# A change to a kernel

A Trainium2 kernel in Tile for eight cores. Each change is traced through the code before it is run; then its result is given, and at the end why.

## The inputs

From the reference program:

~~~python
kernel_name = 'mk_flamingo_gated_d1_seqx_r4_a2100c'
~~~

The reference program's inputs, by name, type and shape, before any split over the cores:

~~~text
x: bfloat16 [32, 128, 512]
ctx_512: bfloat16 [32, 128, 128]
g_xattn: bfloat16 [1]
g_ffn: bfloat16 [1]
L0_ffn_Wr: bfloat16 [512, 7]
L0_ffn_br: bfloat16 [7]
L0_ffn_gate_bias: bfloat16 [7]
L0_ffn_Wup: bfloat16 [7, 512, 512]
L0_ffn_bup: bfloat16 [7, 512]
L0_ffn_Wgate: bfloat16 [7, 512, 512]
L0_ffn_bgate: bfloat16 [7, 512]
L0_ffn_Wdown: bfloat16 [7, 512, 512]
L0_ffn_bdown: bfloat16 [7, 512]
L0_ffn_Wsu: bfloat16 [512, 512]
L0_ffn_bsu: bfloat16 [512]
L0_ffn_Wsg: bfloat16 [512, 512]
L0_ffn_bsg: bfloat16 [512]
L0_ffn_Wsd: bfloat16 [512, 512]
L0_ffn_bsd: bfloat16 [512]
~~~

## The kernel

This version passes the check below.

~~~python
from contextlib import ExitStack
import concourse.bass as bass
import concourse.tile as tile
from concourse import dve_ops, mybir
from concourse.libnrt import PhysicalAddress, logical_to_physical_core_id
from concourse.replica_groups import get_dma_mask_from_physical
F32 = mybir.dt.float32
BF16 = mybir.dt.bfloat16
I32 = mybir.dt.int32
U32 = mybir.dt.uint32
U16 = mybir.dt.uint16
ACTF = mybir.ActivationFunctionType
ALU = mybir.AluOpType
AX = mybir.AxisListType
NB = 4
E = 7
def input_shard_spec():
    ax = ("core_a", "core_b", "hbm")
    return {"x": (ax, None, None), "ctx_512": (ax, None, None)}
KLIM = 200.0
def rsqrt(nc, pool, var, n, tag, res):
    v = pool.tile([128, n], F32, name=f"rs_v{tag}")
    y = pool.tile([128, n], F32, name=f"rs_y{tag}")
    t = pool.tile([128, n], F32, name=f"rs_t{tag}")
    res.append(y)
    nc.vector.tensor_scalar(out=v[:], in0=var, scalar1=1e-5, scalar2=None, op0=ALU.add)
    yield
    nc.vector.tensor_scalar(
        out=y[:].bitcast(I32), in0=v[:].bitcast(I32), scalar1=1, scalar2=None, op0=ALU.logical_shift_right
    )
    yield
    nc.vector.tensor_scalar(
        out=y[:].bitcast(I32), in0=y[:].bitcast(I32), scalar1=-1.0, scalar2=float(0x5F3759DF), op0=ALU.mult, op1=ALU.add
    )
    for _ in range(2):
        yield
        nc.vector.tensor_tensor(out=t[:], in0=y[:], in1=y[:], op=ALU.mult)
        yield
        nc.vector.scalar_tensor_tensor(out=t[:], in0=t[:], scalar=-0.5, in1=v[:], op0=ALU.mult, op1=ALU.mult)
        yield
        nc.vector.scalar_tensor_tensor(out=y[:], in0=t[:], scalar=1.5, in1=y[:], op0=ALU.add, op1=ALU.mult)
    yield
def drain(*gens):
    gens = list(gens)
    while gens:
        for g in list(gens):
            if next(g, gens) is gens:
                gens.remove(g)
def kernel(tc: tile.TileContext, ins: dict, outs: list) -> None:
    nc = tc.nc
    x, ctx = ins["x"], ins["ctx_512"]
    out = outs[0]
    with ExitStack() as st:
        const = st.enter_context(tc.tile_pool(name="const", bufs=1))
        wpool = st.enter_context(tc.tile_pool(name="w", bufs=1))
        small = st.enter_context(tc.tile_pool(name="small", bufs=2))
        psp = st.enter_context(tc.tile_pool(name="psp", bufs=1, space=bass.MemoryType.PSUM))
        work = st.enter_context(tc.tile_pool(name="work", bufs=2))
        def pt(shape, dt, name):
            return psp.tile(shape, dt, name=name, tag="pt", bufs=2)
        def pbig(shape, name):
            return psp.tile(shape, F32, name=name, tag="big", bufs=2)
        def pacc(name):
            return psp.tile([128, 2, 512], F32, name=name, tag="acc", bufs=1)
        call = const.tile([128, NB, 128], BF16, name="call")
        nc.sync.dma_start(out=call[:], in_=ctx[:, :, :].rearrange("b t d -> t b d"))
        xs = []
        for b in range(NB):
            xt = const.tile([128, 512], BF16, name=f"x{b}")
            (nc.scalar if b % 2 == 0 else nc.sync).dma_start(out=xt[:], in_=x[b])
            xs.append(xt)
        gts = const.tile([128, 2], BF16, name="gts")
        rb = const.tile([128, 2, 8], BF16, name="rb")
        nc.gpsimd.memset(rb[:], -1.0e30)
        wr = const.tile([128, 4, 8], BF16, name="wr")
        bst = const.tile([64, 128], BF16, name="bst")
        bdn = const.tile([16, 512], BF16, name="bdn")
        nc.gpsimd.memset(wr[:], 0.0)
        nc.gpsimd.memset(bdn[:], 0.0)
        nc.sync.dma_start(out=gts[:, 0:1], in_=ins["g_xattn"][:].partition_broadcast(128))
        nc.sync.dma_start(out=gts[:, 1:2], in_=ins["g_ffn"][:].partition_broadcast(128))
        nc.sync.dma_start(out=wr[:, :, 0:E], in_=ins["L0_ffn_Wr"][:, :].rearrange("(k p) e -> p k e", p=128))
        nc.sync.dma_start(out=rb[:, 0, 0:E], in_=ins["L0_ffn_br"][:].partition_broadcast(128))
        nc.sync.dma_start(out=rb[:, 1, 0:E], in_=ins["L0_ffn_gate_bias"][:].partition_broadcast(128))
        W = {}
        def load_w(key, ap):
            t = wpool.tile([128, 4, 512], BF16, name=f"w_{key[0]}_{key[1]}")
            nc.sync.dma_start(out=t[:], in_=ap.rearrange("(k p) n -> p k n", p=128))
            W[key] = t
        load_w(("u", 7), ins["L0_ffn_Wsu"][:, :])
        load_w(("g", 7), ins["L0_ffn_Wsg"][:, :])
        load_w(("d", 7), ins["L0_ffn_Wsd"][:, :])
        for e in range(E):
            load_w(("u", e), ins["L0_ffn_Wup"][e])
            load_w(("g", e), ins["L0_ffn_Wgate"][e])
            load_w(("d", e), ins["L0_ffn_Wdown"][e])
        onesb = const.tile([128, 256], BF16, name="onesb")
        nc.vector.memset(onesb[:], 1.0)
        ident = const.tile([128, 128], BF16, name="ident")
        nc.gpsimd.affine_select(
            out=ident[:], in_=onesb[:, 0:128], pattern=[[-1, 128]], compare_op=ALU.is_equal, fill=0.0, base=0,
            channel_multiplier=1)
        xnp, cp, vvs = [], [], []
        for b in range(NB):
            t = const.tile([128, 8, 32], BF16, name=f"cp{b}")
            nc.gpsimd.memset(t[:], 1.0)
            nc.gpsimd.tensor_copy(t[:, :, 0:16], call[:, b, :].rearrange("p (k d) -> p k d", d=16))
            cp.append(t)
            t = const.tile([128, 2, 4, 4, 32], BF16, name=f"xnp{b}")
            (nc.vector if b < 2 else nc.gpsimd).memset(t[:], 0.0)
            xnp.append(t)
        tg = const.tile([128, 2], F32, name="tg")
        for b in range(NB):
            vvs.append(const.tile([128, 8, 17], BF16, name=f"vv{b}"))
            nc.gpsimd.memset(vvs[b][:], 1.0)
        def make_vv(b):
            nc.gpsimd.tensor_scalar(
                out=vvs[b][:, :, 0:16], in0=call[:, b, :].rearrange("p (k d) -> p k d", d=16), scalar1=tg[:, 0:1],
                scalar2=None, op0=ALU.mult)
        nc.scalar.dma_start(out=bst[0:28, :], in_=ins["L0_ffn_bup"][:, :].rearrange("e (k p) -> (e k) p", p=128))
        nc.scalar.dma_start(out=bst[28:32, :], in_=ins["L0_ffn_bsu"][:].rearrange("(k p) -> k p", p=128))
        nc.scalar.dma_start(out=bst[32:60, :], in_=ins["L0_ffn_bgate"][:, :].rearrange("e (k p) -> (e k) p", p=128))
        nc.scalar.dma_start(out=bst[60:64, :], in_=ins["L0_ffn_bsg"][:].rearrange("(k p) -> k p", p=128))
        nc.scalar.dma_start(out=bdn[0:7, :], in_=ins["L0_ffn_bdown"][:, :])
        nc.scalar.dma_start(out=bdn[7:8, :], in_=ins["L0_ffn_bsd"][:].rearrange("(o h) -> o h", o=1))
        ub = const.tile([128, 128], BF16, name="ub")
        bT = const.tile([128, 64], F32, name="bT")
        sel = const.tile([16, E, 128], BF16, name="sel")
        ggs = [const.tile([128, 4, 256], BF16, name=f"gg{i}") for i in range(3)]
        x1s = [const.tile([128, 2, 512], F32, name=f"x1_{g}") for g in range(2)]
        xns = [const.tile([128, 2, 512], BF16, name=f"xn_{g}") for g in range(2)]
        xTs = [const.tile([128, 4, 256], BF16, name=f"xT{g}") for g in range(2)]
        posm = [const.tile([128, 2, 8], F32, name=f"posm{g}") for g in range(2)]
        wpb = [const.tile([128, 2, 16], BF16, name=f"wpb{g}") for g in range(2)]
        wpT = [const.tile([16, 2, 128], BF16, name=f"wpT{g}") for g in range(2)]
        cnts = [const.tile([128, 8, 2], I32, name=f"cnt{g}") for g in range(2)]
        dummy = const.tile([128, 1], F32, name="dummy")
        iota8 = const.tile([128, 8], I32, name="iota8")
        iota256 = const.tile([128, 256], BF16, name="iota256")
        slot = const.tile([128, 2], F32, name="slot")
        def pool_constants():
            for t, pat, cm in ((iota8, [[1, 8]], 0), (iota256, [[1, 256]], 0), (slot, [[128, 2]], 1)):
                nc.gpsimd.iota(t[:], pattern=pat, base=0, channel_multiplier=cm, allow_small_or_imprecise_dtypes=True)
            nc.gpsimd.affine_select(
                out=ub[:], in_=onesb[:, 0:128], pattern=[[1, 128]], compare_op=ALU.is_gt, fill=0.0, base=0,
                channel_multiplier=-1)
            nc.gpsimd.affine_select(
                out=ub[:], in_=ub[:], pattern=[[1, 128]], compare_op=ALU.not_equal, fill=-1024.0, base=0,
                channel_multiplier=-1)
            for g in range(2):
                nc.gpsimd.memset(wpb[g][:, :, 7:8], 1.0)
            nc.gpsimd.memset(sel[:], 1.0)
            nc.gpsimd.affine_select(
                out=sel[:], in_=sel[:], pattern=[[-1, E], [0, 128]], compare_op=ALU.is_equal, fill=0.0, base=-8,
                channel_multiplier=1)
            for t in ggs:
                nc.gpsimd.memset(t[:], 0.0)
        mvs = {}
        rs = {}
        def bn(b, pool, tag=""):
            bs = small.tile([128, 6], F32, name="bs", bufs=4)
            nc.vector.bn_stats(bs[:], xs[b][:])
            return bs
        def aggr(b, bs, mv):
            nc.vector.bn_aggr(mv[:, b % mv.shape[1], :], bs[:])
        def ln1(b, dst, mv, r, ss=(0, 1)):
            k = b % mv.shape[1]
            for s in ss:
                nc.vector.tensor_scalar(
                    out=dst[:, s, :, :, 0:16].rearrange("p g k d -> p k g d"),
                    in0=xs[b][:, s * 256 : s * 256 + 256].rearrange("p (k g d) -> p k g d", g=4, d=16),
                    scalar1=mv[:, k, 0:1], scalar2=r[:, k : k + 1], op0=ALU.subtract, op1=ALU.mult,
                )
        kTs = [const.tile([128, 2, 128], BF16, name=f"kT{b}") for b in range(NB)]
        qTs = [const.tile([128, 2, 4, 128], BF16, name=f"qT{b}") for b in range(NB)]
        def k_pe(b):
            pk = pt([128, 2, 128], BF16, "pk")
            for s in range(2):
                nc.tensor.transpose(pk[:, s, :], cp[b][:, s * 4 : s * 4 + 4, :].rearrange("p k d -> p (k d)"), ident[:])
            return pk
        def q_pe(b, xq):
            pq = pt([128, 2, 4, 128], BF16, "pq")
            for s in range(2):
                for g in range(4):
                    nc.tensor.transpose(pq[:, s, g, :], xq[:, s, g].rearrange("p k d -> p (k d)"), ident[:])
            return pq
        def slow_maxima():
            xq = work.tile([128, 2, 4, 4, 32], BF16, name="xq", tag="P")
            nc.vector.memset(xq[:], 0.0)
            mv = small.tile([128, NB, 2], F32, name="mvs")
            for b in range(NB):
                aggr(b, bn(b, small), mv)
            r = []
            drain(rsqrt(nc, small, mv[:, :, 1], NB, "s", r))
            for b in range(NB):
                ln1(b, xq, mv, r[0])
                pk = k_pe(b)
                nc.vector.tensor_copy(kTs[b][:], pk[:])
                pq = q_pe(b, xq)
                nc.vector.tensor_copy(qTs[b][:], pq[:])
                for s in range(2):
                    mneg = small.tile([128, 4, 4], F32, name="mneg")
                    for j in range(4):
                        ps = pt([128, 4, 128], F32, "ps")
                        for g in range(4):
                            nc.tensor.matmul(
                                ps[:, g, :], lhsT=qTs[b][32 * j : 32 * j + 16, s, g, :],
                                rhs=kTs[b][32 * j : 32 * j + 16, s, :], start=True, stop=True)
                        nc.vector.tensor_reduce(out=mneg[:, :, j], in_=ps[:], axis=AX.X, op=ALU.max)
                    nc.vector.tensor_scalar(
                        out=xnp[b][:, s, :, :, 16], in0=mneg[:], scalar1=-1.0, scalar2=None, op0=ALU.mult)
        Ps = [None] * NB
        def score(b, q):
            s, jp = q // 2, q % 2
            if q == 0:
                Ps[b] = work.tile([128, 8, 512], BF16, name="P", tag="P")
            sc = pbig([128, 2, 512], "sc")
            for jj in range(2):
                j = jp * 2 + jj
                nc.tensor.matmul(
                    sc[:, jj, :], lhsT=kTs[b][32 * j : 32 * j + 17, s, :],
                    rhs=qTs[b][32 * j : 32 * j + 17, s].rearrange("p g t -> p (g t)"), start=True, stop=True,
                )
            k0 = s * 4 + jp * 2
            nc.scalar.activation(Ps[b][:, k0 : k0 + 2, :], sc[:], ACTF.Exp, scale=0.25)
        pos_ = {}
        def values(b):
            pa = pacc("po")
            pos_[b] = po = pa[:, :, 0:272].rearrange("p f (h d) -> p f h d", d=17)
            for k in range(8):
                for g in range(4):
                    nc.tensor.matmul(
                        po[:, k // 4, (k % 4) * 4 + g, :], lhsT=Ps[b][:, k, g * 128 : (g + 1) * 128],
                        rhs=vvs[b][:, k, :], start=True, stop=True,
                    )
        aos = {}
        def g_norm(b):
            po = pos_[b]
            rec = small.tile([128, 2, 16], F32, name="rec")
            nc.vector.reciprocal(rec[:], po[:, :, :, 16])
            yield
            aos[b] = ao = work.tile([128, 512], F32, name="ao")
            nc.vector.tensor_tensor(
                out=ao[:].rearrange("p (f h d) -> p f h d", f=2, d=16),
                in0=po[:, :, :, 0:16], in1=rec[:].unsqueeze(3).to_broadcast([128, 2, 16, 16]), op=ALU.mult,
            )
            yield
        def g_ln2(b, lag=0):
            g, t = b // 2, b % 2
            x1, xT, xn2 = x1s[g][:, t, :], xTs[g], xns[g][:, t, :]
            (nc.gpsimd if b > 1 else nc.vector).tensor_tensor(out=x1, in0=aos[b][:], in1=xs[b][:], op=ALU.add)
            for _ in range(1 + lag):
                yield
            mv2 = small.tile([128, 2], F32, name="mv2")
            bs2 = small.tile([128, 6], F32, name="bs2")
            nc.vector.bn_stats(bs2[:], x1)
            yield
            nc.vector.bn_aggr(mv2[:], bs2[:])
            yield
            r = []
            yield from rsqrt(nc, small, mv2[:, 1:2], 1, "b", r)
            nc.vector.tensor_scalar(
                out=xn2, in0=x1, scalar1=mv2[:, 0:1], scalar2=r[0][:], op0=ALU.subtract, op1=ALU.mult)
            for _ in range(1 + lag):
                yield
            px = pt([128, 4, 128], BF16, "px")
            for k in range(4):
                nc.tensor.transpose(px[:, k, :], xn2[:, k * 128 : (k + 1) * 128], ident[:])
            for _ in range(1 + lag):
                yield
            nc.vector.tensor_copy(xT[:, :, t * 128 : (t + 1) * 128], px[:])
            for _ in range(1 + lag):
                yield
        def g_router(g, lag=0):
            xT = xTs[g]
            pg = pt([128, 2, 8], F32, "pg")
            for t in range(2):
                for k in range(4):
                    nc.tensor.matmul(
                        pg[:, t, :], lhsT=xT[:, k, t * 128 : (t + 1) * 128], rhs=wr[:, k, :],
                        start=(k == 0), stop=(k == 3),
                    )
            for _ in range(1 + lag):
                yield
            gate = small.tile([128, 2, 8], F32, name="gate")
            bg = small.tile([128, 2, 8], F32, name="bg")
            nc.vector.tensor_tensor(
                out=gate[:], in0=pg[:], in1=rb[:, 0:1, :].to_broadcast([128, 2, 8]), op=ALU.add)
            yield
            nc.vector.tensor_tensor(
                out=bg[:], in0=gate[:], in1=rb[:, 1:2, :].to_broadcast([128, 2, 8]), op=ALU.add)
            yield
            mx = small.tile([128, 2, 8], F32, name="mx")
            mi = small.tile([128, 2, 8], U32, name="mi")
            for t in range(2):
                nc.vector.max(out=mx[:, t, :], in_=bg[:, t, :])
            yield
            for t in range(2):
                nc.vector.max_index(out=mi[:, t, :], in_max=mx[:, t, :], in_values=bg[:, t, :])
            yield
            oh = small.tile([128, 2, 2, 8], F32, name="oh")
            nc.vector.tensor_tensor(
                out=oh[:], in0=iota8[:].unsqueeze(1).unsqueeze(1).to_broadcast([128, 2, 2, 8]),
                in1=mi[:, :, 0:2].bitcast(I32).unsqueeze(3).to_broadcast([128, 2, 2, 8]), op=ALU.is_equal,
            )
            yield
            M = small.tile([128, 2, 8], BF16, name="M")
            nc.vector.tensor_tensor(out=M[:], in0=oh[:, :, 0, :], in1=oh[:, :, 1, :], op=ALU.add)
            Mh = small.tile([128, 2, 8], F32, name="Mh")
            yield
            nc.vector.tensor_scalar(out=Mh[:], in0=M[:], scalar1=0.5, scalar2=None, op0=ALU.mult)
            for _ in range(lag):
                yield
            pp = pt([128, 3, 8], F32, "pp")
            nc.tensor.matmul(pp[:, 0, :], lhsT=ub[:], rhs=M[:, 0, :], start=True, stop=True)
            nc.tensor.matmul(pp[:, 1, :], lhsT=ub[:], rhs=M[:, 1, :], start=True, stop=False)
            nc.tensor.matmul(pp[:, 1, :], lhsT=onesb[:, 0:128], rhs=M[:, 0, :], start=False, stop=True)
            nc.tensor.matmul(pp[:, 2, :], lhsT=onesb[:, 0:128], rhs=M[:, 0, :], start=True, stop=False)
            nc.tensor.matmul(pp[:, 2, :], lhsT=onesb[:, 0:128], rhs=M[:, 1, :], start=False, stop=True)
            yield
            mg = small.tile([128, 2, 8], F32, name="mg")
            nc.vector.tensor_tensor(out=mg[:], in0=Mh[:], in1=gate[:], op=ALU.mult)
            yield
            gs = small.tile([128, 2], F32, name="gs")
            nc.vector.tensor_reduce(out=gs[:], in_=mg[:], axis=AX.X, op=ALU.add)
            for _ in range(1 + lag):
                yield
            nc.vector.tensor_scalar(out=posm[g][:], in0=pp[:, 0:2, :], scalar1=1024.0, scalar2=None, op0=ALU.add)
            z = small.tile([128, 2, 8], F32, name="z")
            nc.vector.tensor_tensor(
                out=z[:], in0=gate[:], in1=gs[:].unsqueeze(2).to_broadcast([128, 2, 8]), op=ALU.subtract)
            for _ in range(lag):
                yield
            nc.scalar.activation(z[:], z[:], ACTF.Tanh)
            yield
            nc.vector.tensor_scalar(
                out=wpb[g][:, :, 8:16], in0=pp[:, 0:2, :], scalar1=1024.0, scalar2=None, op0=ALU.add)
            nc.vector.tensor_scalar(out=cnts[g][:, :, 0], in0=pp[:, 2, :], scalar1=1.0, scalar2=None, op0=ALU.max)
            bigc = small.tile([128, 8], F32, name="bigc")
            nc.vector.tensor_scalar(
                out=bigc[:], in0=pp[:, 2, :], scalar1=128.5, scalar2=511.0, op0=ALU.is_gt, op1=ALU.mult)
            for _ in range(1 + lag):
                yield
            nc.vector.tensor_scalar(out=cnts[g][:, :, 1], in0=bigc[:], scalar1=1.0, scalar2=None, op0=ALU.add)
            nc.vector.scalar_tensor_tensor(
                out=wpb[g][:, :, 0:7], in0=z[:, :, 0:7], scalar=1.0, in1=Mh[:, :, 0:7], op0=ALU.add, op1=ALU.mult)
            for _ in range(1 + lag):
                yield
            pw = pt([16, 2, 128], BF16, "pw")
            for t in range(2):
                nc.tensor.transpose(pw[:, t, :], wpb[g][:, t, :], ident[:])
            for _ in range(1 + lag):
                yield
            nc.vector.tensor_copy(wpT[g][:], pw[:])
            yield
        regs = {}
        def load_regs(i, g, e):
            why = "a count of 256 tokens, at least 1, and one of two constants"
            for eng, nm in ((nc.tensor, "pe"), (nc.scalar, "act"), (nc.vector, "dve")):
                _, (n, n2) = nc.values_load_multi_w_load_instructions(
                    cnts[g][0:1, e, :], engines=[eng.engine], min_val=1, max_val=512,
                    skip_runtime_bounds_check_because=why)
                r = [eng.shape_register((i % 8) * 4 + k) for k in range(3)]
                eng.move_shape(r, [[(1, n)], [(1, n2)], [(1, n), (256, 4)]])
                regs[nm, g, e], regs[nm + "2", g, e], regs[nm + "4", g, e] = r
        def dyn(ap, key, g, e):
            return ap if e == 7 else ap.shape_from_register(regs[key, g, e])
        state = {}
        background = []
        def bg(n=1):
            for _ in range(n):
                if background and next(background[0], background) is background:
                    background.pop(0)
        def stage_d(i, g, e):
            while g and background:
                bg()
            s = state[i] = {}
            if e == 7:
                s["x"] = xTs[g]
                return
            load_regs(i, g, e)
            S = work.tile([128, 2, 256], BF16, name="S", bufs=3)
            for t in range(2):
                nc.gpsimd.tensor_scalar(
                    out=S[:, t, :], in0=iota256[:], scalar1=posm[g][:, t, e : e + 1], scalar2=None, op0=ALU.is_equal)
            ps = pt([128, 512], F32, "pst")
            nc.tensor.matmul(
                ps[:, 0:256], lhsT=sel[:, e, :], rhs=wpT[g][:].rearrange("p t c -> p (t c)"), start=True, stop=True)
            for c in range(2):
                for t in range(2):
                    nc.tensor.matmul(
                        ps[:, 256 + c : 257 + c], lhsT=S[:, t, c * 128 : (c + 1) * 128], rhs=wpb[g][:, t, e : e + 1],
                        start=(t == 0), stop=(t == 1))
            ST = work.tile([128, 2, 256], BF16, name="ST", bufs=5)
            for c in range(2):
                nc.vector.tensor_scalar(
                    out=ST[:, c, :], in0=ps[:, 0:256], scalar1=slot[:, c : c + 1], scalar2=None, op0=ALU.is_equal)
                bg()
            pr = small.tile([128, 2], F32, name="pr", bufs=6)
            nc.vector.tensor_copy(pr[:], ps[:, 256:258])
            px = pbig([128, 4, 256], "pxg")
            for m in range(4):
                for t in range(2):
                    nc.tensor.matmul(
                        dyn(px[:, m, :], "pe", g, e), lhsT=xns[g][:, t, m * 128 : (m + 1) * 128],
                        rhs=dyn(S[:, t, :], "pe", g, e), start=(t == 0), stop=(t == 1))
            xg = work.tile([128, 4, 256], BF16, name="xg", bufs=3)
            nc.vector.tensor_copy(dyn(xg[:], "dve4", g, e), dyn(px[:], "dve4", g, e))
            bg()
            s["x"], s["ST"], s["pr"] = xg, ST, pr
        def ffn_up(i, g, e, kind, src):
            p = pbig([128, 4, 256], "p" + kind)
            for m in range(4):
                for k in range(4):
                    nc.tensor.matmul(
                        dyn(p[:, m, :], "pe", g, e), lhsT=W[kind, e][:, k, m * 128 : (m + 1) * 128],
                        rhs=dyn(src[:, k, :], "pe", g, e), start=(k == 0), stop=(k == 3))
            return p
        def stage_u(i, g, e):
            s = state[i]
            p = ffn_up(i, g, e, "u", s["x"])
            s["u"] = work.tile([128, 4, 256], BF16, name="u", bufs=3)
            for m in range(4):
                nc.vector.tensor_scalar(
                    out=dyn(s["u"][:, m, :], "dve", g, e), in0=dyn(p[:, m, :], "dve", g, e),
                    scalar1=bT[:, e * 4 + m : e * 4 + m + 1], scalar2=None, op0=ALU.add)
                bg()
        def stage_g(i, g, e):
            s = state[i]
            p = ffn_up(i, g, e, "g", s["u"])
            sg = work.tile([128, 4, 256], BF16, name="sg")
            for m in range(4):
                nc.scalar.activation(
                    dyn(sg[:, m, :], "act", g, e), dyn(p[:, m, :], "act", g, e), ACTF.Silu,
                    bias=bT[:, 32 + e * 4 + m : 33 + e * 4 + m])
            s["sg"] = sg
        def stage_m(i, g, e):
            s = state[i]
            sg = s["sg"]
            s["gg"] = gg = ggs[i % 3]
            for m in range(4):
                if e == 7:
                    nc.vector.tensor_tensor(out=gg[:, m, :], in0=sg[:, m, :], in1=s["u"][:, m, :], op=ALU.mult)
                else:
                    nc.vector.custom_op(
                        dve_ops.TENSOR_TENSOR_REDUCE, out=dyn(gg[:, m, :], "dve", g, e),
                        in0=dyn(sg[:, m, :], "dve", g, e), in1=dyn(s["u"][:, m, :], "dve", g, e), s0=0.0, s1=1.0)
                bg()
        def first(g):
            if g in accs:
                return False
            accs[g] = pacc(f"acc{g}")
            return True
        accs = {}
        def stage_dn(i, g, e):
            s = state[i]
            gg = s["gg"]
            if e == 7:
                st0 = first(g)
                for t in range(2):
                    for k in range(4):
                        nc.tensor.matmul(
                            accs[g][:, t, :], lhsT=gg[:, k, t * 128 : (t + 1) * 128], rhs=W["d", 7][:, k, :],
                            start=st0 and k == 0, stop=False)
                    nc.tensor.matmul(accs[g][:, t, :], lhsT=wpT[g][:, t, :], rhs=bdn[:], start=False, stop=False)
                return
            y = work.tile([128, 2, 512], BF16, name="y", bufs=3)
            for c in range(2):
                py = pt([128, 512], F32, "py")
                for k in range(4):
                    o, w = py[:], W["d", e][:, k, :]
                    if c:
                        o, w = o.shape_from_register(regs["pe2", g, e]), w.shape_from_register(regs["pe2", g, e])
                    nc.tensor.matmul(
                        o, lhsT=gg[:, k, c * 128 : (c + 1) * 128], rhs=w, start=(k == 0), stop=(k == 3))
                if c == 0:
                    nc.scalar.mul(y[:, 0, :], py[:], s["pr"][:, 0:1])
                else:
                    r = regs["act2", g, e]
                    nc.scalar.activation(
                        y[:, 1, :].shape_from_register(r), py[:].shape_from_register(r), ACTF.Identity, scale=s["pr"][:, 1:2])
            s["y"] = y
        def stage_c(i, g, e, last, cc):
            s = state[i]
            if e == 7:
                return
            st0 = first(g)
            for t in range(2):
                for c in range(2):
                    o, w = accs[g][:, t, :], s["y"][:, c, :]
                    if c:
                        o, w = o.shape_from_register(regs["pe2", g, e]), w.shape_from_register(regs["pe2", g, e])
                    nc.tensor.matmul(
                        o, lhsT=s["ST"][:, c, t * 128 : (t + 1) * 128], rhs=w, start=st0 and c == 0,
                        stop=last and c == 1)
                if last:
                    finish_tile(g, t, cc)
        every = nc.dram_tensor("every", [2, 2, 7, 128, 512], BF16)
        o4 = out[:, :, :].rearrange("(r g b) t h -> g b r t h", g=2, b=2)
        ET = mybir.EngineType
        def finish_tile(g, t, cc):
            res = work.tile([128, 512], BF16, name="res")
            nc.vector.scalar_tensor_tensor(
                out=res[:], in0=accs[g][:, t, :], scalar=tg[:, 1:2], in1=x1s[g][:, t, :], op0=ALU.mult, op1=ALU.add)
            ev = every[g, t]
            recv = cc.sems[2 * g + t]
            for arm in tc.SwitchCoreId([ET.Pool, ET.SP], n=256):
                rank = arm.logical % 8
                base = arm.logical - rank
                if rank:
                    phys = logical_to_physical_core_id(base, arm.node_id_4)
                    pa = PhysicalAddress.from_phys(phys, node_id=arm.node_id_4)
                    mask = get_dma_mask_from_physical(arm.pa.phys, phys)
                    cc.remote_dma(
                        ev[rank - 1], res[:], remote_sem=recv, pid=pa.pnc, routing_id=pa.rid, dma_engine_mask=mask)
                else:
                    if g == 0 and t == 0:
                        cc.wait_entry_barrier(synchronizes=[every[:, :, :, :, :]])
                    n = 0
                    for r in range(1, 8):
                        sp = logical_to_physical_core_id(base + r, arm.node_id_4)
                        n += bin(get_dma_mask_from_physical(sp, arm.pa.phys)).count("1")
                    nc.sync.dma_start(out=o4[g, t, 0], in_=res[:])
                    cc.wait_inc(recv, n, acquire=[ev])
                    nc.sync.dma_start(out=o4[g, t, 1:8], in_=ev)
        jobs = [(0, 7)] + [(0, e) for e in range(E)] + [(1, 0), (1, 7)] + [(1, e) for e in range(1, E)]
        N = len(jobs)
        def step(i):
            if i < N:
                stage_g(i, *jobs[i])
            if i - 1 < N:
                stage_dn(i - 1, *jobs[i - 1])
            if i < N:
                stage_m(i, *jobs[i])
            if i + 1 < N:
                stage_u(i + 1, *jobs[i + 1])
            j = i - 2
            if j >= 0:
                g, e = jobs[j]
                stage_c(j, g, e, j + 1 == N or jobs[j + 1][0] != g, cc)
            if i + 2 < N:
                stage_d(i + 2, *jobs[i + 2])
        def attention_phase():
            nc.scalar.activation(dummy[:], onesb[:, 0:1], ACTF.Exp)
            mvA = const.tile([128, 2, 2], F32, name="mvA")
            mvB = const.tile([128, 2, 2], F32, name="mvB")
            ksq = work.tile([128, NB * 128], F32, name="ksq", tag="P")
            nc.scalar.activation(ksq[:], call[:].rearrange("p b d -> p (b d)"), ACTF.Square)
            nc.scalar.activation(tg[:], gts[:], ACTF.Tanh)
            bs0 = bn(0, small)
            kn = const.tile([128, 32], F32, name="kn")
            nc.vector.tensor_reduce(out=kn[:], in_=ksq[:].rearrange("p (k d) -> p k d", d=16), axis=AX.X, op=ALU.add)
            aggr(0, bs0, mvA)
            kok = const.tile([128, 32], BF16, name="kok")
            nc.vector.tensor_scalar(out=kok[:], in0=kn[:], scalar1=KLIM, scalar2=None, op0=ALU.is_le)
            bs1 = bn(1, small)
            pf = pt([128, 32], F32, "pf")
            nc.tensor.matmul(pf[:], lhsT=onesb[:, 0:128], rhs=kok[:], start=True, stop=True)
            kmin = const.tile([128, 1], F32, name="kmin")
            nc.vector.tensor_reduce(out=kmin[:], in_=pf[:], axis=AX.X, op=ALU.min)
            aggr(1, bs1, mvA)
            kflag = const.tile([128, 1], I32, name="kflag")
            nc.vector.tensor_scalar(out=kflag[:], in0=kmin[:], scalar1=127.5, scalar2=None, op0=ALU.is_lt)
            flag = nc.values_load(
                kflag[0:1, 0:1], engines=[ET.PE, ET.DVE], min_val=0, max_val=1,
                skip_runtime_bounds_check_because="a comparison writes 0 or 1")
            with tc.If(flag > 0):
                slow_maxima()
            for b in range(NB):
                make_vv(b)
            pool_constants()
            rA, rB = [], []
            pk0, pk1 = k_pe(0), k_pe(1)
            def g_kT():
                nc.vector.tensor_copy(kTs[0][:], pk0[:])
                yield
                yield
                nc.vector.tensor_copy(kTs[1][:], pk1[:])
            drain(rsqrt(nc, const, mvA[:, :, 1], 2, "A", rA), g_kT())
            ln1(0, xnp[0], mvA, rA[0])
            pq0 = q_pe(0, xnp[0])
            ln1(1, xnp[1], mvA, rA[0])
            nc.vector.tensor_copy(qTs[0][:, 0], pq0[:, 0])
            score(0, 0)
            score(0, 1)
            nc.vector.tensor_copy(qTs[0][:, 1], pq0[:, 1])
            pq1 = q_pe(1, xnp[1])
            bs2 = bn(2, small)
            score(0, 2)
            score(0, 3)
            nc.vector.tensor_copy(qTs[1][:], pq1[:])
            bs3 = bn(3, small)
            aggr(2, bs2, mvB)
            aggr(3, bs3, mvB)
            pk2, pk3 = k_pe(2), k_pe(3)
            def g_kT2():
                yield
                nc.vector.tensor_copy(kTs[2][:], pk2[:])
                yield
                yield
                nc.vector.tensor_copy(kTs[3][:], pk3[:])
            score(1, 0)
            drain(rsqrt(nc, const, mvB[:, :, 1], 2, "B", rB), g_kT2())
            ln1(2, xnp[2], mvB, rB[0])
            pq2 = q_pe(2, xnp[2])
            ln1(3, xnp[3], mvB, rB[0])
            nc.vector.tensor_copy(qTs[2][:], pq2[:])
            score(1, 1)
            values(0)
            pq3 = q_pe(3, xnp[3])
            nc.vector.tensor_copy(qTs[3][:], pq3[:])
            drain(g_norm(0))
            score(1, 2)
            score(1, 3)
            pb = pt([128, 64], BF16, "pb")
            nc.tensor.transpose(pb[:], bst[:], ident[0:64, 0:64])
            l0 = g_ln2(0)
            for _ in range(4):
                next(l0)
            nc.vector.tensor_copy(bT[:], pb[:])
            score(2, 0)
            score(2, 1)
            values(1)
            def b1():
                yield from g_norm(1)
                yield from g_ln2(1)
            drain(b1(), l0)
            score(2, 2)
            score(2, 3)
            score(3, 0)
            score(3, 1)
        with tc.collective(
            replica_groups=[list(range(8))], shared_outs=[every[:, :, :, :, :]], sems=4
        ) as cc:
            with tc.manual_schedule(engines={ET.PE, ET.Activation, ET.DVE}):
                attention_phase()
                values(2)
                r0 = g_router(0)
                next(r0)
                score(3, 2)
                score(3, 3)
                nc.scalar.activation(dummy[:], onesb[:, 0:1], ACTF.Silu)
                def tail_b():
                    gens = [g_ln2(2, 3), g_ln2(3, 3)]
                    while gens:
                        for x in list(gens):
                            if next(x, gens) is gens:
                                gens.remove(x)
                        yield
                    yield from g_router(1, 3)
                drain(g_norm(2))
                values(3)
                stage_d(0, *jobs[0])
                drain(r0)
                drain(g_norm(3))
                background.append(tail_b())
                stage_u(0, *jobs[0])
                stage_g(0, *jobs[0])
                stage_d(1, *jobs[1])
                stage_m(0, *jobs[0])
                stage_u(1, *jobs[1])
                stage_d(2, *jobs[2])
                for i in range(1, N + 2):
                    step(i)
~~~

## The check

Each version is built for the chip and then run in the instruction-level simulator with its race detector on. The run must end, and the outputs must be finite and agree with the reference within bounds. A version can fail by a data race, a semaphore race, a deadlock, NaN or inf, wrong values, a read of memory that it has not written, or a refusal by the build. The simulator fills memory that was never written with NaN and refuses most reads of bytes that still belong to an earlier tile. Tile gives a tile its slot at its first write; tiles of one tag take their slots in the order in which the code first writes them, while other ready work may be reordered; a deadlock over slots is found when the kernel is built.

## Change 1, to the kernel above

~~~diff
--- before.py
+++ after.py
@@ -117,12 +117,6 @@
             nc.gpsimd.tensor_scalar(
                 out=vvs[b][:, :, 0:16], in0=call[:, b, :].rearrange("p (k d) -> p k d", d=16), scalar1=tg[:, 0:1],
                 scalar2=None, op0=ALU.mult)
-        nc.scalar.dma_start(out=bst[0:28, :], in_=ins["L0_ffn_bup"][:, :].rearrange("e (k p) -> (e k) p", p=128))
-        nc.scalar.dma_start(out=bst[28:32, :], in_=ins["L0_ffn_bsu"][:].rearrange("(k p) -> k p", p=128))
-        nc.scalar.dma_start(out=bst[32:60, :], in_=ins["L0_ffn_bgate"][:, :].rearrange("e (k p) -> (e k) p", p=128))
-        nc.scalar.dma_start(out=bst[60:64, :], in_=ins["L0_ffn_bsg"][:].rearrange("(k p) -> k p", p=128))
-        nc.scalar.dma_start(out=bdn[0:7, :], in_=ins["L0_ffn_bdown"][:, :])
-        nc.scalar.dma_start(out=bdn[7:8, :], in_=ins["L0_ffn_bsd"][:].rearrange("(o h) -> o h", o=1))
         ub = const.tile([128, 128], BF16, name="ub")
         bT = const.tile([128, 64], F32, name="bT")
         sel = const.tile([16, E, 128], BF16, name="sel")
@@ -139,6 +133,12 @@
         iota256 = const.tile([128, 256], BF16, name="iota256")
         slot = const.tile([128, 2], F32, name="slot")
         def pool_constants():
+            nc.gpsimd.dma_start(out=bst[0:28, :], in_=ins["L0_ffn_bup"][:, :].rearrange("e (k p) -> (e k) p", p=128))
+            nc.gpsimd.dma_start(out=bst[28:32, :], in_=ins["L0_ffn_bsu"][:].rearrange("(k p) -> k p", p=128))
+            nc.gpsimd.dma_start(out=bst[32:60, :], in_=ins["L0_ffn_bgate"][:, :].rearrange("e (k p) -> (e k) p", p=128))
+            nc.gpsimd.dma_start(out=bst[60:64, :], in_=ins["L0_ffn_bsg"][:].rearrange("(k p) -> k p", p=128))
+            nc.gpsimd.dma_start(out=bdn[0:7, :], in_=ins["L0_ffn_bdown"][:, :])
+            nc.gpsimd.dma_start(out=bdn[7:8, :], in_=ins["L0_ffn_bsd"][:].rearrange("(o h) -> o h", o=1))
             for t, pat, cm in ((iota8, [[1, 8]], 0), (iota256, [[1, 256]], 0), (slot, [[128, 2]], 1)):
                 nc.gpsimd.iota(t[:], pattern=pat, base=0, channel_multiplier=cm, allow_small_or_imprecise_dtypes=True)
             nc.gpsimd.affine_select(
@@ -247,7 +247,7 @@
             yield
         def g_ln2(b, lag=0):
             g, t = b // 2, b % 2
-            x1, xT, xn2 = x1s[g][:, t, :], xTs[g], xns[g][:, t, :]
+            x1, xn2 = x1s[g][:, t, :], xns[g][:, t, :]
             (nc.gpsimd if b > 1 else nc.vector).tensor_tensor(out=x1, in0=aos[b][:], in1=xs[b][:], op=ALU.add)
             for _ in range(1 + lag):
                 yield
@@ -263,6 +263,9 @@
                 out=xn2, in0=x1, scalar1=mv2[:, 0:1], scalar2=r[0][:], op0=ALU.subtract, op1=ALU.mult)
             for _ in range(1 + lag):
                 yield
+        def g_ln2_t(b, lag=0):
+            g, t = b // 2, b % 2
+            xT, xn2 = xTs[g], xns[g][:, t, :]
             px = pt([128, 4, 128], BF16, "px")
             for k in range(4):
                 nc.tensor.transpose(px[:, k, :], xn2[:, k * 128 : (k + 1) * 128], ident[:])
@@ -408,26 +411,28 @@
             nc.vector.tensor_copy(dyn(xg[:], "dve4", g, e), dyn(px[:], "dve4", g, e))
             bg()
             s["x"], s["ST"], s["pr"] = xg, ST, pr
-        def ffn_up(i, g, e, kind, src):
-            p = pbig([128, 4, 256], "p" + kind)
-            for m in range(4):
+        def ffn_up(p, g, e, kind, src, ms=range(4)):
+            for m in ms:
                 for k in range(4):
                     nc.tensor.matmul(
                         dyn(p[:, m, :], "pe", g, e), lhsT=W[kind, e][:, k, m * 128 : (m + 1) * 128],
                         rhs=dyn(src[:, k, :], "pe", g, e), start=(k == 0), stop=(k == 3))
-            return p
+        def u_out(i, g, e, p, ms=range(4)):
+            for m in ms:
+                nc.vector.tensor_scalar(
+                    out=dyn(state[i]["u"][:, m, :], "dve", g, e), in0=dyn(p[:, m, :], "dve", g, e),
+                    scalar1=bT[:, e * 4 + m : e * 4 + m + 1], scalar2=None, op0=ALU.add)
+                bg()
         def stage_u(i, g, e):
             s = state[i]
-            p = ffn_up(i, g, e, "u", s["x"])
+            p = pbig([128, 4, 256], "pu")
             s["u"] = work.tile([128, 4, 256], BF16, name="u", bufs=3)
-            for m in range(4):
-                nc.vector.tensor_scalar(
-                    out=dyn(s["u"][:, m, :], "dve", g, e), in0=dyn(p[:, m, :], "dve", g, e),
-                    scalar1=bT[:, e * 4 + m : e * 4 + m + 1], scalar2=None, op0=ALU.add)
-                bg()
+            ffn_up(p, g, e, "u", s["x"])
+            u_out(i, g, e, p)
         def stage_g(i, g, e):
             s = state[i]
-            p = ffn_up(i, g, e, "g", s["u"])
+            p = pbig([128, 4, 256], "pg")
+            ffn_up(p, g, e, "g", s["u"])
             sg = work.tile([128, 4, 256], BF16, name="sg")
             for m in range(4):
                 nc.scalar.activation(
@@ -600,46 +605,57 @@
                 yield
                 nc.vector.tensor_copy(kTs[3][:], pk3[:])
             score(1, 0)
+            score(1, 1)
             drain(rsqrt(nc, const, mvB[:, :, 1], 2, "B", rB), g_kT2())
             ln1(2, xnp[2], mvB, rB[0])
+            ln1(3, xnp[3], mvB, rB[0])
+            values(0)
+            drain(g_norm(0))
+            score(1, 2)
             pq2 = q_pe(2, xnp[2])
-            ln1(3, xnp[3], mvB, rB[0])
             nc.vector.tensor_copy(qTs[2][:], pq2[:])
-            score(1, 1)
-            values(0)
+            score(1, 3)
             pq3 = q_pe(3, xnp[3])
             nc.vector.tensor_copy(qTs[3][:], pq3[:])
-            drain(g_norm(0))
-            score(1, 2)
-            score(1, 3)
-            pb = pt([128, 64], BF16, "pb")
-            nc.tensor.transpose(pb[:], bst[:], ident[0:64, 0:64])
-            l0 = g_ln2(0)
+            score(2, 0)
+            def both(b):
+                yield from g_ln2(b)
+                yield from g_ln2_t(b)
+            l0 = both(0)
             for _ in range(4):
                 next(l0)
-            nc.vector.tensor_copy(bT[:], pb[:])
-            score(2, 0)
             score(2, 1)
             values(1)
+            score(2, 2)
+            score(2, 3)
             def b1():
                 yield from g_norm(1)
-                yield from g_ln2(1)
-            drain(b1(), l0)
-            score(2, 2)
-            score(2, 3)
+                yield from both(1)
+            b1_ = b1()
+            for _ in range(4):
+                next(l0)
+                next(b1_)
             score(3, 0)
+            for _ in range(6):
+                next(l0)
+                next(b1_)
             score(3, 1)
+            values(2)
+            for _ in range(4):
+                next(b1_)
+            score(3, 2)
+            drain(l0, b1_)
         with tc.collective(
             replica_groups=[list(range(8))], shared_outs=[every[:, :, :, :, :]], sems=4
         ) as cc:
             with tc.manual_schedule(engines={ET.PE, ET.Activation, ET.DVE}):
                 attention_phase()
-                values(2)
                 r0 = g_router(0)
                 next(r0)
-                score(3, 2)
                 score(3, 3)
                 nc.scalar.activation(dummy[:], onesb[:, 0:1], ACTF.Silu)
+                pb = pt([128, 64], BF16, "pb")
+                nc.tensor.transpose(pb[:], bst[:], ident[0:64, 0:64])
                 def tail_b():
                     gens = [g_ln2(2, 3), g_ln2(3, 3)]
                     while gens:
@@ -647,18 +663,39 @@
                             if next(x, gens) is gens:
                                 gens.remove(x)
                         yield
+                    yield from g_ln2_t(2, 3)
+                    yield from g_ln2_t(3, 3)
                     yield from g_router(1, 3)
+                for _ in range(6):
+                    next(r0)
+                j0 = jobs[0]
+                stage_d(0, *j0)
+                p0 = pbig([128, 4, 256], "pu")
+                state[0]["u"] = work.tile([128, 4, 256], BF16, name="u", bufs=3)
+                ffn_up(p0, *j0, "u", xTs[0], (0, 1))
+                next(r0)
+                nc.vector.tensor_copy(bT[:], pb[:])
+                next(r0)
                 drain(g_norm(2))
+                u_out(0, *j0, p0, (0,))
+                next(r0)
+                u_out(0, *j0, p0, (1,))
+                ffn_up(p0, *j0, "u", xTs[0], (2,))
+                next(r0)
+                next(r0)
+                u_out(0, *j0, p0, (2,))
+                ffn_up(p0, *j0, "u", xTs[0], (3,))
+                next(r0)
                 values(3)
-                stage_d(0, *jobs[0])
+                next(r0)
+                u_out(0, *j0, p0, (3,))
                 drain(r0)
                 drain(g_norm(3))
                 background.append(tail_b())
-                stage_u(0, *jobs[0])
-                stage_g(0, *jobs[0])
                 stage_d(1, *jobs[1])
-                stage_m(0, *jobs[0])
+                stage_g(0, *j0)
                 stage_u(1, *jobs[1])
+                stage_m(0, *j0)
                 stage_d(2, *jobs[2])
                 for i in range(1, N + 2):
                     step(i)
~~~

### Trace

1. Hunks in order.
 - Six bias loads into `bst` and `bdn` move from the scalar queue to `nc.gpsimd.dma_start` inside `pool_constants`.
 - `g_ln2` loses its transpose tail, which becomes `g_ln2_t` (tag `pt`, `xTs`).
 - `ffn_up` takes a tile and a list `ms`; `u_out` is new; `stage_u` and `stage_g` allocate tag `big` themselves.
 - In `attention_phase`, scores, values (tag `acc`), norms and transposes are reordered; `values(2)` and `score(3, 2)` move in; `pb` moves out.
 - The main block advances `r0` by hand, fills `p0` piecewise, calls `stage_d(1)` before `stage_g(0)` and `stage_u(1)` before `stage_m(0)`, and lengthens `tail_b`.

2. Bias loads. Is a reader ahead of them? `pool_constants()` runs outside the `tc.If`, before any use. `bst` is read by `nc.tensor.transpose(pb[:], bst[:], ...)` in the main block. Its rows 0:28, 28:32, 32:60 and 60:64 cover all 64. `bdn` is zeroed by the earlier gpsimd memset, then rows 0:7 and 7:8 are loaded; rows 8 to 15 stay zero. The loads do not cast, since the same operands went through HWDGE, where the Trainium skill's DMA page allows no cast; plain copies are legal from GpSimd. The tracked tiles order memset, load and read.

3. Counting `g_ln2` yields at lag 0: 1 after the add, 1 after `bn_stats`, 1 after `bn_aggr`, 9 in `rsqrt`, 1 after `xn2`, so 13. `g_ln2_t` adds 2, so `both` has 15. `l0` is advanced 4+4+6 = 14 times, and no bare `next` exhausts it. `b1_` has 2+15 = 17 and is advanced 4+6+4 = 14. `drain(l0, b1_)` finishes both.

4. Tag `pt`, two slots, in attention. Written in order, outside the `tc.If`: `pf`, `pk0`, `pk1`, `pq0`, `pq1`, `pk2`, `pk3`, `pq2`, `pq3`, px(0), px(1). `pq2` needs pk2's copy, which ran in the drain with `g_kT2`; `pq3` needs pk3's copy, same drain. px(0) is transposed at l0's 14th advance and copied first thing in the final drain. px(1) comes at b1_'s 16th, with at most px(0) beside it. `score` and `values` use other tags. No PE write precedes, in the fixed order, the copy that frees its slot.

5. Tags `P` and `acc`. Ps[2] is first written at `score(2, 0)`, after `values(0)` read Ps[0]. Ps[3] is first written at `score(3, 0)`, after `values(1)`. For `acc`: po(1) needs `g_norm(0)`, drained earlier. po(2) at `values(2)` needs `g_norm(1)`, the first two advances of `b1_`, before `score(3, 0)`. po(3) at `values(3)` needs `drain(g_norm(2))`, placed above it. acc0 in `stage_dn(0)` follows `drain(g_norm(3))`. Tag `ao`: aos[2] reuses aos[0], whose reader ran at l0's first advance.

6. Inputs of the moved scores: `score(1, 1)` needs `qTs[1]` and `kTs[1]`, both copied before `score(1, 0)`. `score(2, 0)` follows the `qTs[2]` copy; `score(3, 0)` follows `qTs[3]`. `values(2)` follows all four scores of b=2, and `values(3)` follows `score(3, 3)`.

7. Router by hand. `g_router(0)` yields 15 times; bare advances are 1+6+1+1+1+2+1+1 = 14. Is `pb` a slot trap? pg takes one slot and `pb` the other. `gate` reads pg at advance 2; pp is written at advance 8 into pg's slot. `tensor_copy(bT[:], pb[:])` follows directly. pp's last readers are at advance 12, and pw is written at 14. There is always a free slot.

8. `p0`. `ffn_up(p0, ..., (0, 1))` fills bank 0 from `xTs[0]`, both halves written by the final drain. m=2 and m=3 lie in bank 1. Does `start=True` for m=3 damage m=2? The PSUM page says the start flag clears bits, not data, and m=2's group is already finished. PE writing m=3 against DVE reading m=2 in one bank is a cross-engine pair on one tile, which Tile's bank tracker serializes. `bT` is copied before `u_out(0, *j0, p0, (0,))`. `background` is empty there, so `bg()` does nothing. All four m are read before `stage_g(0)` uses u.

9. Tag `big` afterwards: sc(3,3), p0, pxg(1), pg(0), pu(1), pxg(2). pxg(1) needs the last Exp; pg(0) needs `u_out` m=3; pu(1) needs the xg copy inside `stage_d(1)`; pxg(2) needs pg(0)'s Silu on ACT or pu(1)'s reads. All are issued earlier. `stage_m(0)` after `stage_u(1)` loses nothing: `u` has three slots and `sg` two.

10. `tail_b` against foreground `pt`. Calls per place: `stage_d` 3, `stage_u` 4, `stage_m` 4. The prologue uses calls 1 to 14; step 1 uses 15-25, step 2 26-36, step 3 37-47, step 4 48-58, step 5 59-69, step 6 from 70.
 - Both `g_ln2` end at call 20. px(2) is written at 21 and copied at 25; pst(3) is the only other live tile, and call 25 follows the xg copy. The next `py` comes after it.
 - px(3): written at 29, copied at 33, between `stage_m(2)` and `stage_u(3)`, with no foreground `pt` tile between.
 - pg: 37, read at 41. pp: 50, last read at 60.
 - pw: 68, copied at 72, both before the first `stage_d` with g=1.

11. Does pp, live over `stage_dn(4)` in step 5, block the `py` tiles? If a `py` used the other slot, it would free itself through the ACT scaling. If it had to await pp, call 60 in `stage_m(5)` would need only `stage_g(5)`, issued on PE and ACT before that `stage_dn`; the pp readers at 60 do not read the Tanh result. There is no cycle. The same holds for pw in step 6: call 72 lies in `stage_m(6)`, whose Silu precedes `stage_dn(5)` on ACT.

12. Does pst live with two background tiles? px, px, pg, pp and pw are sequential: each one's readers are emitted before the next is written. At most one stands beside pst. The old interleaving opened px(2) and px(3) together, so the new one asks for less.

13. First uses for g=1: `stage_d(8)` in step 6 runs `while g and background`, but the tail has ended at call 73 in `stage_m(6)`. `cnts[1]`, `posm[1]`, `wpT[1]` and `xTs[1]` are then written. `xTs[1]` is read first by job 9.

14. New calls: `ffn_up(p0, *j0, "u", xTs[0], (2,))` and `u_out(0, *j0, p0, (0,))` match their signatures. For e=7, `dyn` returns the plain view, and no registers are needed.

15. Weighing: no fault was found. The riskiest access is the split use of `p0` and the held `pb` over two `pt` slots; `nc.vector.tensor_copy(bT[:], pb[:])`, ahead of the pw transposes and of the first `u_out`, closes it. The forecast is a pass, the residual risk being a slot cycle in the background tail.

Verdict before the run: it passes the check (chance of passing: 83 in 100).

### Result

The version passed the check.

## Why change 1 passed

A near version deadlocked:

~~~text
concourse.bass_interp.DeadlockException: Deadlock detected!
Tile S_1764 (needed by I-1765, InstTensorScalarPtr from kernel.py::384) is waiting for a slot of tag 'S' (without tag= or offset=, a tile's tag is its name) of pool 'work' (bufs=3); all of that tag's slots are held by S_1345, S_1481, S_1630.
Tile pst_1348 (needed by I-1349, InstMatmult from kernel.py::387) is waiting for a slot of tag 'pt' of pool 'psp' (bufs=2); all of that tag's slots are held by px_1297, px_1302.
If the tiles on a line above must be live at the same time, raise bufs= for their tag or give some of them another tag.
[cut]
~~~

From that version to this one:

~~~diff
--- before.py
+++ after.py
@@ -248,5 +248,5 @@
         def g_ln2(b, lag=0):
             g, t = b // 2, b % 2
-            x1, xT, xn2 = x1s[g][:, t, :], xTs[g], xns[g][:, t, :]
+            x1, xn2 = x1s[g][:, t, :], xns[g][:, t, :]
             (nc.gpsimd if b > 1 else nc.vector).tensor_tensor(out=x1, in0=aos[b][:], in1=xs[b][:], op=ALU.add)
             for _ in range(1 + lag):
@@ -264,4 +264,7 @@
             for _ in range(1 + lag):
                 yield
+        def g_ln2_t(b, lag=0):
+            g, t = b // 2, b % 2
+            xT, xn2 = xTs[g], xns[g][:, t, :]
             px = pt([128, 4, 128], BF16, "px")
             for k in range(4):
@@ -616,5 +619,8 @@
             nc.vector.tensor_copy(qTs[3][:], pq3[:])
             score(2, 0)
-            l0 = g_ln2(0)
+            def both(b):
+                yield from g_ln2(b)
+                yield from g_ln2_t(b)
+            l0 = both(0)
             for _ in range(4):
                 next(l0)
@@ -625,5 +631,5 @@
             def b1():
                 yield from g_norm(1)
-                yield from g_ln2(1)
+                yield from both(1)
             b1_ = b1()
             for _ in range(4):
@@ -658,4 +664,6 @@
                                 gens.remove(x)
                         yield
+                    yield from g_ln2_t(2, 3)
+                    yield from g_ln2_t(3, 3)
                     yield from g_router(1, 3)
                 for _ in range(6):
~~~

The place most likely to break is the `pt` tag (two slots) during background work. Prologue calls of `bg()` number 14 (`stage_d` 3, `stage_u` 4, `stage_m` 4, `stage_d` 3). Step 1 then makes calls 15-18 in `stage_m`, 19-22 in `stage_u`, 23-25 in `stage_d(3)`.

In the near version both `g_ln2(2, 3)` and `g_ln2(3, 3)` opened a px at call 20 and copied it at call 24. `stage_d(3)` emits its `pst` matmuls before call 23, and the DVE `is_equal` ops that read `pst` stand ahead of the px copies on a hand-ordered queue. `pst` therefore waits for a px slot, and the copies wait behind reads of `pst`. The message prints this: `pst_1348` waits, with the slots held by `px_1297` and `px_1302`. By the count above that `pst` is `stage_d(3)`'s, the first one written after call 20.

Here `yield from g_ln2_t(2, 3)` runs to its end before `yield from g_ln2_t(3, 3)`. px(2) lives over calls 21-25 and px(3) over 29-33, so one slot stays free for `pst`.

The kernel before change 1 also opened both together. Its prologue made 18 calls, so call 24 fell inside `stage_u(2)`, before `stage_d(3)`. The rule, slots freed only after readers, comes from the code and message.

On a chip. No chip run of this version is shown, and a pass in the simulator leaves that open.

The trace in hindsight. The forecast was right. Step 10 decided it: its call numbers (14 in the prologue, px(2) 21-25, px(3) 29-33, pg 37, pp 50-60, pw 68-72) recount correctly, and step 12 names the joint opening that deadlocked the near version.

Step 13 is false in "`xTs[1]` is read first by job 9": `g_router(1, 3)` reads it at call 37, after both copies at 25 and 33.

Step 15 names `p0` and `pb` as the riskiest access; the near run shows the background px pair was. The pass settles the doubt left there about a slot cycle in the tail. No step rested on left-out lines.

To carry over. When a change reorders a prologue that advances background generators a fixed number of calls, recount which foreground stage each PSUM tile's opening and copy fall in, and check that a slot of its tag is left for the tile that stage allocates.
